# Quantised LoRA linear residual, then token-selected channel mixing with a residual

A Trainium2 kernel in raw Bass, and a series of changes to it. Each change is traced through the code, then its result is given.

The kernel first mixes channels: the experts picked by token, raised by one on the diagonal, become block-diagonal 128 by 128 matrices in `blocks`, and the tensor engine multiplies `x` by them in eight pairs to give z. The weight of each of four units goes through LoRA addition, normalization, a quantization against the codebook thresholds in up to eight jumps, and a correction, with `fixed` carrying the residual's identity; codebooks with more than nine used levels get a full search on the pool engine. Unit weights are turned through PSUM bank 0 and, like z, split into high and low float32r halves. Fifteen full products and two half products then accumulate in PSUM, are copied out by the scalar engine and stored by the sync engine. Every cross-engine order is a hand-written semaphore count, and the vector and pool engines also wait on their own step counts.

## The reference

~~~python
import numpy as np
import jax
import jax.numpy as jnp
def _softmax(x, axis=-1):
    return jax.nn.softmax(x, axis=axis)
def _gelu(x):
    return jax.nn.gelu(x, approximate=True)
def _silu(x):
    return jax.nn.silu(x)
def _sigmoid(x):
    return jax.nn.sigmoid(x)
def _layernorm(x, axis=-1, eps=1e-05):
    m = jnp.mean(x, axis=axis, keepdims=True)
    v = jnp.var(x, axis=axis, keepdims=True)
    return (x - m) / jnp.sqrt(v + eps)
def _scatter_add(tgt, idx, src, axis=0):
    return tgt.at[idx].add(src)
def _segment_sum(src, seg, n):
    return jax.ops.segment_sum(src, seg, n)
kernel_name = 'mk_cond_resid_d2_seqx_r8_1b612b'
def setup_inputs(seed: int=0):
    np.random.seed(seed)
    _w = jnp.asarray
    def _rec_inputs():
        import jax
        import jax.numpy as jnp
        _rk = jax.random.key(seed)
        x = -0.000125 + 0.9999 * jax.random.normal(jax.random.fold_in(_rk, 1), (64, 32, 512), jnp.float32)
        _lenS = 32 - jax.random.randint(jax.random.fold_in(_rk, 7), (64,), 0, max(1, 32 // 4) + 1, jnp.int32)
        _lenS2 = 32 - jax.random.randint(jax.random.fold_in(_rk, 8), (64,), 0, max(1, 32 // 4) + 1, jnp.int32)
        condB_codebook = -0.0625 + 0.715345 * jax.random.normal(jax.random.fold_in(_rk, 11), (64,), jnp.float32)
        itok_B_0_15 = jax.random.randint(jax.random.fold_in(_rk, 12), (64,), 0, 16, jnp.int32)
        return (x, condB_codebook, itok_B_0_15)
    x, condB_codebook, itok_B_0_15 = _rec_inputs()
    def _L0_cond_setup():
        import jax, jax.numpy as jnp
        import numpy as np
        GROUP = 128
        LORA_ALPHA = 32.0
        LORA_RANK = 64
        key = jax.random.key(seed)
        k1, k2, k3, k4 = jax.random.split(key, 4)
        O, I = (512, 512)
        x = jax.random.normal(k1, (4, 256, I), dtype=jnp.float32)
        weight = jax.random.normal(k2, (O, I), dtype=jnp.float32) * 0.02
        wg = weight.reshape(O, I // GROUP, GROUP)
        scale_log = jnp.log(jnp.clip(jnp.max(jnp.abs(wg), axis=2, keepdims=True), 1e-05))
        codebook = jnp.array([-1.0, -0.25, 0.0, 1.0], dtype=jnp.float32)
        lora_A = jax.random.normal(k3, (LORA_RANK, I), dtype=jnp.float32) * 0.02
        lora_B = jax.random.normal(k4, (O, LORA_RANK), dtype=jnp.float32) * 0.02
        return {'x': x, 'weight': weight, 'scale_log': scale_log, 'codebook': codebook, 'lora_A': lora_A, 'lora_B': lora_B}
    _L0_cond_all = _L0_cond_setup()
    _L0_cond_in = {k: v for k, v in _L0_cond_all.items() if k in ('weight', 'scale_log', 'lora_A', 'lora_B')}
    del _L0_cond_all
    def _L1_cond_setup():
        import jax, jax.numpy as jnp
        import numpy as np
        B, C, T = (64, 32, 512)
        S, D = (16, 32)
        key = jax.random.key(seed)
        k1, k2, k3 = jax.random.split(key, 3)
        x = jax.random.normal(k1, (B, C, T), dtype=jnp.float32)
        condition = jax.random.randint(k2, (B,), 0, S, dtype=jnp.int64)
        bound = float(np.sqrt(6.0 / C))
        weights = jax.random.uniform(k3, (S, C, D), dtype=jnp.float32, minval=-bound, maxval=bound)
        return {'x': x, 'condition': condition, 'weights': weights}
    _L1_cond_all = _L1_cond_setup()
    _L1_cond_in = {k: v for k, v in _L1_cond_all.items() if k in ('weights',)}
    del _L1_cond_all
    return {'x': x, 'condB_codebook': condB_codebook, 'itok_B_0_15': itok_B_0_15, 'L0_cond_weight': _L0_cond_in['weight'], 'L0_cond_scale_log': _L0_cond_in['scale_log'], 'L0_cond_lora_A': _L0_cond_in['lora_A'], 'L0_cond_lora_B': _L0_cond_in['lora_B'], 'L1_cond_weights': _L1_cond_in['weights']}
def reference(x, condB_codebook, itok_B_0_15, L0_cond_weight, L0_cond_scale_log, L0_cond_lora_A, L0_cond_lora_B, L1_cond_weights):
    import jax
    import jax.numpy as jnp
    def _L0_cond_ref(x, weight, scale_log, codebook, lora_A, lora_B):
        import jax, jax.numpy as jnp
        import numpy as np
        GROUP = 128
        LORA_ALPHA = 32.0
        LORA_RANK = 64
        O, I = weight.shape
        lora_delta = lora_B @ lora_A * (LORA_ALPHA / LORA_RANK)
        cb = codebook / jnp.clip(jnp.max(jnp.abs(codebook)), 1e-08)
        scale = jnp.exp(scale_log)
        wg = (weight + lora_delta).reshape(O, I // GROUP, GROUP)
        normalized = wg / scale
        thresholds = (cb[:-1] + cb[1:]) * 0.5
        idx = jnp.searchsorted(thresholds, normalized, side='left')
        quantized = cb[idx]
        w = jax.lax.stop_gradient(quantized - normalized) + normalized
        w_q = (w * scale).reshape(O, I)
        w_eff = w_q + lora_delta
        return x @ w_eff.T
    def _L1_cond_ref(x, condition, weights):
        import jax, jax.numpy as jnp
        import numpy as np
        B, C, T = (64, 32, 512)
        S, D = (16, 32)
        W = weights[condition]
        return jnp.einsum('bct,bcd->bdt', x, W)
    x = x + _L0_cond_ref(x, L0_cond_weight, L0_cond_scale_log, condB_codebook, L0_cond_lora_A, L0_cond_lora_B)
    x = x + _L1_cond_ref(x, itok_B_0_15, L1_cond_weights)
    return x
_drawn_inputs = setup_inputs
def setup_inputs(seed=0):
    import zlib
    import numpy as np
    out = dict(_drawn_inputs(seed))
    spreads = {}
    factors = {}
    for name, (base, spread) in spreads.items():
        noise = np.random.default_rng([zlib.crc32(name.encode()), seed]).standard_normal(out[name].shape)
        drawn = base * np.exp(spread * noise) if base else spread * noise
        out[name] = jnp.asarray(drawn.astype(out[name].dtype))
    for name, factor in factors.items():
        out[name] = (out[name] * factor).astype(out[name].dtype)
    return out
~~~

## The kernel

This version passes the check below.

~~~python
from contextlib import ExitStack
import concourse.bass as bass
from concourse import mybir
ALU = mybir.AluOpType
ACT = mybir.ActivationFunctionType
F32 = mybir.dt.float32
F32R = mybir.dt.float32r
I32 = mybir.dt.int32
AX_X = mybir.AxisListType.X
P = 128
BIG = 1.5e38
SLOTS = 8
LORA_SCALE = 32.0 / 64.0
LOG2E = 1.4426950408889634
LN2_HI = 0.693359375
LN2_LO = -2.12194440e-4
ROUND = 1.5 * 2.0 ** 23 + 127.0
EXP_COEFFS = [1 / 5040.0, 1 / 720.0, 1 / 120.0, 1 / 24.0, 1 / 6.0, 0.5, 1.0]
B, C, T, O, R, L, NE = 64, 32, 512, 512, 64, 64, 16
PB = P // C
RT = B * C // P
OC = O // P
G = T // P
PAIRS = RT // 2
NB = 4
N_OUT = OC * NB
WARM_UP = 10
N_BANKS = 8
TURN_BANK = 0
LORA_BANKS = (0, 1, 6, 7)
Z_SLOTS = 3
FIRST_Z_BANK = 2
OUT_BANKS = (1, 2, 3, 4)
LAST_BANKS = (6, 7)
def build(nc, x, codebook, tokens, weight, scale_log, lora_a, lora_bt, experts, out):
    x_rows = x.rearrange("(r p) t -> p r t", p=P)
    with ExitStack() as ctx:
        def sb(name, shape, dt=F32):
            return ctx.enter_context(nc.sbuf_tensor(name, shape, dt))
        def sem(name):
            return ctx.enter_context(nc.semaphore(name))
        x_sb = sb("x_sb", [P, RT, T])
        w_sb = sb("w_sb", [P, OC, T])
        la_sb = sb("la_sb", [R, T])
        lbt_sb = sb("lbt_sb", [R, O])
        slog = sb("slog", [P, OC * G])
        cb_raw = sb("cb_raw", [P, L])
        tok_sb = sb("tok_sb", [P, 1], I32)
        pick = sb("pick", [P, C * C])
        turned_pick = sb("turned_pick", [P, C, 2 * RT])
        blocks = sb("blocks", [P, RT, P])
        ident = sb("ident", [P, P])
        minus_ident = sb("minus_ident", [P, P], F32R)
        cb = sb("cb", [P, L])
        half_cb = sb("half_cb", [P, L])
        cbmax = sb("cbmax", [P, 2])
        tree = sb("tree", [P, L + 1])
        used = sb("used", [P, L])
        unused = sb("unused", [P, L])
        level = sb("level", [P, L])
        held = sb("held", [P, L + 1])
        step = sb("step", [P, L])
        slot_step = sb("slot_step", [P, L])
        step_up = sb("step_up", [P, L])
        key = sb("key", [P, L])
        match = sb("match", [P, SLOTS + 1, L])
        top = sb("top", [P, SLOTS])
        top_step = sb("top_step", [P, SLOTS])
        base = sb("base", [P, 1])
        count = sb("count", [P, 1])
        few = sb("few", [P, 1])
        count_i = sb("count_i", [P, 1], I32)
        warm_sb = sb("warm_sb", [P, 1])
        NSC = OC * G
        e_x = sb("e_x", [P, NSC])
        e_t = sb("e_t", [P, NSC])
        e_k = sb("e_k", [P, NSC])
        e_r = sb("e_r", [P, NSC])
        e_2k = sb("e_2k", [P, NSC])
        e_p = sb("e_p", [P, 2, NSC])
        scale = sb("scale", [P, OC, G])
        rscale = sb("rscale", [P, OC, G])
        delta = sb("delta", [P, OC, T])
        wg = sb("wg", [P, OC, T])
        norm = sb("norm", [P, OC, T])
        fixed = wg
        jump = sb("jump", [P, 3, T])
        acc = sb("acc", [P, T])
        eff = sb("eff", [P, 2, T])
        one_level = sb("one_level", [P, 2])
        search = sb("search", [P, 2, T])
        m_hi = sb("m_hi", [P, OC, T], F32R)
        m_lo = sb("m_lo", [P, OC, T], F32R)
        z_hi = sb("z_hi", [P, G, RT * P], F32R)
        z_lo = sb("z_lo", [P, G, RT * P], F32R)
        out_sb = x_sb
        ps = ctx.enter_context(nc.psum_tensor("ps", [P, N_BANKS, T], F32))
        lora_a_in = sem("lora_a_in")
        lora_b_in = sem("lora_b_in")
        slog_in = sem("slog_in")
        cb_in = sem("cb_in")
        tok_in = sem("tok_in")
        w_in = [sem(f"w_in{u}") for u in range(OC)]
        x_in = [sem(f"x_in{i}") for i in range(PAIRS)]
        pick_in = sem("pick_in")
        pick_raised = sem("pick_raised")
        pick_turned = sem("pick_turned")
        blocks_ready = sem("blocks_ready")
        pool_block_ready = sem("pool_block_ready")
        pool_step = sem("pool_step")
        ident_ready = sem("ident_ready")
        blocks_clear = sem("blocks_clear")
        minus_ready = sem("minus_ready")
        lora_ready = sem("lora_ready")
        delta_ready = sem("delta_ready")
        levels_counted = sem("levels_counted")
        scaled = sem("scaled")
        wg_ready = [sem(f"wg_ready{u}") for u in range(OC)]
        normed = [sem(f"normed{u}") for u in range(OC)]
        fixed_made = sem("fixed_made")
        fixed_ready = sem("fixed_ready")
        eff_ready = sem("eff_ready")
        turned = sem("turned")
        m_hi_ready = sem("m_hi_ready")
        m_lo_ready = sem("m_lo_ready")
        z_ready = sem("z_ready")
        z_hi_ready = sem("z_hi_ready")
        z_less_hi = sem("z_less_hi")
        z_lo_ready = sem("z_lo_ready")
        warm = sem("warm")
        out_ready = sem("out_ready")
        out_copied = sem("out_copied")
        last_copied = sem("last_copied")
        stored = sem("stored")
        dve_step = sem("dve_step")
        search_step = sem("search_step")
        level_read = sem("level_read")
        HN = T // 2
        def z_banks(p):
            first = FIRST_Z_BANK + 2 * (p % Z_SLOTS)
            return slice(first, first + 2)
        def z_bank(r):
            return ps[:, FIRST_Z_BANK + 2 * (r // 2 % Z_SLOTS) + r % 2].rearrange("p (g n) -> p g n", g=G)
        def pair(zz, p):
            return zz[:, :, 2 * p * P:2 * (p + 1) * P].rearrange("t g (s n) -> t s g n", s=2)
        def out_bank(n):
            return ps[:, OUT_BANKS[n % len(OUT_BANKS)]]
        def own_block(q):
            return blocks[q * C:(q + 1) * C, :, q * C:(q + 1) * C]
        def turned_block(q):
            return turned_pick[q * C:(q + 1) * C, :, 0:RT].rearrange("p d r -> p r d")
        turn_bank = ps[:, TURN_BANK].rearrange("p (g o) -> p g o", g=G)
        block = ctx.enter_context(nc.Block())
        @block.sync
        def _(sp):
            sp.dma_start(tok_sb[:], tokens.rearrange("(p o) -> p o", o=1)).then_inc(tok_in, 16)
            sp.dma_start(slog[:], scale_log).then_inc(slog_in, 16)
            def load_x(i):
                sp.dma_start(x_sb[:, 2 * i:2 * i + 2], x_rows[:, 2 * i:2 * i + 2]).then_inc(x_in[i], 16)
            def load_w(u):
                sp.dma_start(w_sb[:, u], weight[u * P:(u + 1) * P]).then_inc(w_in[u], 16)
            sp.wait_ge(tok_in, 16)
            load_x(0)
            load_w(0)
            load_x(1)
            load_x(2)
            load_w(1)
            load_x(3)
            load_x(4)
            load_w(2)
            load_w(3)
            load_x(5)
            load_x(6)
            load_x(7)
            for n in range(N_OUT - 1):
                u, b = n // NB, n % NB
                sp.wait_ge(out_copied, n + 1)
                sp.dma_start(out[u * P:(u + 1) * P, b * T:(b + 1) * T], out_sb[:, n]).then_inc(stored, 16)
            for half in range(2):
                sp.wait_ge(last_copied, half + 1)
                at = (NB - 1) * T + half * HN
                sp.dma_start(out[(OC - 1) * P:OC * P, at:at + HN],
                             out_sb[:, N_OUT - 1, half * HN:(half + 1) * HN]).then_inc(stored, 16)
            sp.wait_ge(stored, 16 * (N_OUT + 1))
        @block.gpsimd
        def _(pool):
            done = [0]
            def run(ins):
                done[0] += 1
                ins.then_inc(pool_step, 1)
                return done[0]
            def need(n):
                pool.wait_ge(pool_step, n)
            need(run(nc.gpsimd.memset(ident[:], 0.0)))
            nc.gpsimd.affine_select(out=ident[:], in_=ident[:], compare_op=ALU.not_equal, fill=1.0, base=0,
                                    pattern=[[-1, P]], channel_multiplier=1).then_inc(ident_ready, 1)
            nc.gpsimd.memset(blocks[:], 0.0).then_inc(blocks_clear, 1)
            pool.wait_ge(tok_in, 16)
            nc.gpsimd.indirect_dma_start(pick[:], None, experts, bass.IndirectOffsetOnAxis(ap=tok_sb[:, 0:1], axis=0)
                                         ).then_inc(pick_in, 16)
            pool.wait_ge(pick_in, 16)
            diagonal = pick[:, 0:C * C:C + 1]
            nc.gpsimd.tensor_scalar(diagonal, diagonal, 1.0, None, ALU.add).then_inc(pick_raised, 1)
            pool.wait_ge(blocks_clear, 1)
            pool.wait_ge(pick_turned, 1)
            nc.gpsimd.tensor_copy(own_block(1), turned_block(1)).then_inc(pool_block_ready, 1)
            pool.wait_ge(pool_block_ready, 1)
            searched = [0]
            def search_all(u):
                first = searched[0]
                searched[0] += 1 + 4 * L + 2 * G
                pool.wait_ge(normed[u], 1)
                nc.gpsimd.memset(search[:, 1], 0.0).then_inc(search_step, 1)
                pool.wait_ge(search_step, first + 1)
                with pool.Fori(0, L) as k:
                    nc.gpsimd.tensor_copy(one_level[:, 0:1], tree[:, bass.ds(k, 1)]).then_inc(search_step, 1)
                    nc.gpsimd.tensor_copy(one_level[:, 1:2], step[:, bass.ds(k, 1)]).then_inc(search_step, 1)
                    pool.wait_ge(search_step, k * 4 + (first + 3))
                    pool.sem_inc(level_read, 1)
                    nc.gpsimd.tensor_scalar(search[:, 0], norm[:, u], one_level[:, 0:1], one_level[:, 1:2],
                                            ALU.is_gt, ALU.mult).then_inc(search_step, 1)
                    pool.wait_ge(search_step, k * 4 + (first + 4))
                    nc.gpsimd.tensor_tensor(search[:, 1], search[:, 1], search[:, 0], ALU.add
                                            ).then_inc(search_step, 1)
                    pool.wait_ge(search_step, k * 4 + (first + 5))
                    pool.sem_inc(level_read, 1)
                for g in range(G):
                    group = slice(g * P, (g + 1) * P)
                    nc.gpsimd.tensor_scalar(search[:, 0, group], search[:, 1, group], scale[:, u, g:g + 1], None,
                                            ALU.mult).then_inc(search_step, 1)
                pool.wait_ge(search_step, first + 1 + 4 * L + G)
                for g in range(G):
                    group = slice(g * P, (g + 1) * P)
                    nc.gpsimd.tensor_tensor(fixed[:, u, group], fixed[:, u, group], search[:, 0, group], ALU.add
                                            ).then_inc(search_step, 1)
                pool.wait_ge(search_step, searched[0])
            def add_identity(u):
                pool.wait_ge(fixed_made, u + 1)
                own = fixed[:, u, u * P:(u + 1) * P]
                need(run(nc.gpsimd.tensor_tensor(own, own, ident[:], ALU.add)))
            pool.wait_ge(levels_counted, 1)
            used_levels = pool.value_load(count_i[0:1, 0:1], min_val=1, max_val=L)
            add_identity(0)
            with pool.If(used_levels > SLOTS + 1):
                search_all(0)
            pool.sem_inc(fixed_ready, 1)
            for u in range(1, OC):
                add_identity(u)
            with pool.If(used_levels > SLOTS + 1):
                for u in range(1, OC):
                    search_all(u)
            pool.sem_inc(fixed_ready, OC - 1)
        @block.scalar
        def _(act):
            act.dma_start(cb_raw[:], codebook.rearrange("(o l) -> o l", o=1).broadcast_to([P, L])
                          ).then_inc(cb_in, 16)
            act.dma_start(lbt_sb[:], lora_bt).then_inc(lora_b_in, 16)
            act.dma_start(la_sb[:], lora_a).then_inc(lora_a_in, 16)
            act.wait_ge(ident_ready, 1)
            nc.scalar.activation(warm_sb[:], ident[:, 0:1], ACT.Copy).then_inc(warm, 1)
            nc.scalar.activation(minus_ident[:], ident[:], ACT.Copy, scale=-1.0).then_inc(minus_ready, 1)
            for u in range(OC):
                act.wait_ge(lora_ready, u + 1)
                nc.scalar.activation(delta[:, u], ps[:, LORA_BANKS[u]], ACT.Copy, scale=LORA_SCALE
                                     ).then_inc(delta_ready, 1)
            act.wait_ge(blocks_clear, 1)
            act.wait_ge(pick_turned, 1)
            for q in (2, 3):
                nc.scalar.activation(own_block(q), turned_block(q), ACT.Copy).then_inc(blocks_ready, 1)
            def high_z(p):
                act.wait_ge(z_ready, p + 1)
                nc.scalar.activation(pair(z_hi, p), ps[:, z_banks(p)].rearrange("t s (g n) -> t s g n", g=G), ACT.Copy
                                     ).then_inc(z_hi_ready, 1)
            def low_z(p):
                act.wait_ge(z_less_hi, p + 1)
                nc.scalar.activation(pair(z_lo, p), ps[:, z_banks(p)].rearrange("t s (g n) -> t s g n", g=G), ACT.Copy
                                     ).then_inc(z_lo_ready, 1)
            def normalize(u):
                act.wait_ge(scaled, 1)
                act.wait_ge(wg_ready[u], 1)
                for g in range(G):
                    group = slice(g * P, (g + 1) * P)
                    last = nc.scalar.activation(norm[:, u, group], wg[:, u, group], ACT.Copy, scale=rscale[:, u, g:g + 1])
                last.then_inc(normed[u], 1)
            def high_m(u):
                act.wait_ge(turned, u + 1)
                nc.scalar.activation(m_hi[:, u].rearrange("p (g o) -> p g o", g=G), turn_bank, ACT.Copy
                                     ).then_inc(m_hi_ready, 1)
            def copy_out(n):
                act.wait_ge(out_ready, n + 1)
                nc.scalar.activation(out_sb[:, n], out_bank(n), ACT.Copy).then_inc(out_copied, 1)
            for p in range(PAIRS):
                high_z(p)
                if p > 0:
                    low_z(p - 1)
            high_m(0)
            low_z(PAIRS - 1)
            for n in range(N_OUT - 1):
                copy_out(n)
                if n % NB == 2 and n // NB + 1 < OC:
                    high_m(n // NB + 1)
            for half in range(2):
                act.wait_ge(out_ready, N_OUT + half)
                nc.scalar.activation(out_sb[:, N_OUT - 1, half * HN:(half + 1) * HN], ps[:, LAST_BANKS[half], 0:HN],
                                     ACT.Copy).then_inc(last_copied, 1)
        @block.tensor
        def _(pe):
            pe.wait_ge(ident_ready, 1)
            for _ in range(WARM_UP):
                nc.tensor.matmul(ps[:, FIRST_Z_BANK, 0:P], ident[:], ident[:], start=True, stop=True)
            def lora(u):
                nc.tensor.matmul(ps[:, LORA_BANKS[u]], lbt_sb[:, u * P:(u + 1) * P], la_sb[:], start=True, stop=True
                                 ).then_inc(lora_ready, 1)
            def make_z(p):
                pe.wait_ge(x_in[p], 16)
                pe.wait_ge(blocks_clear, 1)
                pe.wait_ge(blocks_ready, PB - 1)
                pe.wait_ge(pool_block_ready, 1)
                if p == Z_SLOTS - 1:
                    pe.wait_ge(delta_ready, OC)
                if p >= Z_SLOTS:
                    pe.wait_ge(z_lo_ready, p - Z_SLOTS + 1)
                for r in (2 * p, 2 * p + 1):
                    for g in range(G):
                        last = nc.tensor.matmul(z_bank(r)[:, g], x_sb[:, r, g * P:(g + 1) * P], blocks[:, r],
                                                start=(g == 0), stop=False, skip_group_check=True)
                last.then_inc(z_ready, 1)
            def less_high(p):
                pe.wait_ge(z_hi_ready, p + 1)
                for r in (2 * p, 2 * p + 1):
                    last = nc.tensor.matmul(z_bank(r), minus_ident[:], z_hi[:, :, r * P:(r + 1) * P],
                                            start=False, stop=True, skip_group_check=True)
                last.then_inc(z_less_hi, 1)
            def turn(u):
                if u == 0:
                    pe.wait_ge(delta_ready, 1)
                else:
                    pe.wait_ge(m_lo_ready, u)
                for g in range(G):
                    pe.wait_ge(eff_ready, u * G + g + 1)
                    last = nc.tensor.transpose(turn_bank[:, g, :], eff[:, u % 2, g * P:(g + 1) * P], ident[:])
                last.then_inc(turned, 1)
            def accumulate(dst, u, n_cols):
                k = 0
                for mm, zz in ((m_hi, z_lo), (m_hi, z_hi), (m_lo, z_hi)):
                    if mm is m_lo:
                        pe.wait_ge(m_lo_ready, u + 1)
                    for g in range(G):
                        last = nc.tensor.matmul(dst, mm[:, u, g * P:(g + 1) * P], zz[:, g, n_cols],
                                                start=(k == 0), stop=(k == 3 * G - 1))
                        k += 1
                last.then_inc(out_ready, 1)
            def product(n):
                u, b = n // NB, n % NB
                pe.wait_ge(m_hi_ready, u + 1)
                if n == 0:
                    pe.wait_ge(delta_ready, OC)
                    pe.wait_ge(z_lo_ready, 2)
                if n == 1:
                    pe.wait_ge(z_lo_ready, PAIRS)
                if n >= len(OUT_BANKS):
                    pe.wait_ge(out_copied, n - len(OUT_BANKS) + 1)
                accumulate(out_bank(n), u, slice(b * T, (b + 1) * T))
            pe.wait_ge(lora_b_in, 16)
            pe.wait_ge(lora_a_in, 16)
            for u in range(OC):
                lora(u)
            pe.wait_ge(minus_ready, 1)
            for p in range(PAIRS):
                make_z(p)
                if p > 0:
                    less_high(p - 1)
            turn(0)
            less_high(PAIRS - 1)
            for n in range(N_OUT - 1):
                product(n)
                if n % NB == 2 and n // NB + 1 < OC:
                    turn(n // NB + 1)
            for half in range(2):
                at = (NB - 1) * T + half * HN
                accumulate(ps[:, LAST_BANKS[half], 0:HN], OC - 1, slice(at, at + HN))
        @block.vector
        def _(dve):
            done = [0]
            def run(ins):
                done[0] += 1
                ins.then_inc(dve_step, 1)
                return done[0]
            def need(n):
                dve.wait_ge(dve_step, n)
            V = nc.vector
            dve.wait_ge(slog_in, 16)
            a = run(V.tensor_scalar(e_x[:], slog[:], -87.0, 88.0, ALU.max, ALU.min))
            dve.wait_ge(cb_in, 16)
            b = run(V.tensor_reduce(cbmax[:, 0:1], cb_raw[:], AX_X, ALU.max, apply_absolute_value=True))
            need(a)
            a = run(V.tensor_scalar(e_t[:], e_x[:], LOG2E, ROUND, ALU.mult, ALU.add))
            need(b)
            b = run(V.tensor_scalar(cbmax[:, 1:2], cbmax[:, 0:1], 1e-8, None, ALU.max))
            need(a)
            a = run(V.tensor_scalar(e_k[:], e_t[:], ROUND, None, ALU.subtract))
            need(b)
            b = run(V.reciprocal(cbmax[:, 0:1], cbmax[:, 1:2]))
            need(a)
            a = run(V.scalar_tensor_tensor(e_r[:], e_k[:], -LN2_HI, e_x[:], ALU.mult, ALU.add))
            need(b)
            b = run(V.tensor_scalar(half_cb[:], cb_raw[:], cbmax[:, 0:1], 0.5, ALU.mult, ALU.mult))
            need(a)
            a = run(V.scalar_tensor_tensor(e_r[:], e_k[:], -LN2_LO, e_r[:], ALU.mult, ALU.add))
            run(V.memset(tree[:, 0:1], -BIG))
            run(V.memset(tree[:, L:L + 1], BIG))
            run(V.memset(held[:, 0:1], 0.0))
            need(b)
            b = run(V.tensor_tensor(tree[:, 1:L], half_cb[:, 0:L - 1], half_cb[:, 1:L], ALU.add))
            run(V.tensor_scalar(cb[:], cb_raw[:], cbmax[:, 0:1], None, ALU.mult))
            run(V.tensor_scalar(e_2k[:].bitcast(I32), e_t[:].bitcast(I32), 23, None, ALU.logical_shift_left))
            need(a)
            a = run(V.tensor_scalar(e_p[:, 0], e_r[:], EXP_COEFFS[0], None, ALU.mult))
            n_exp = 1
            s = L // 4
            while s >= 1:
                nodes, low, high = tree[:, s:L:2 * s], tree[:, 0:L:2 * s], tree[:, 2 * s:L + 1:2 * s]
                need(b)
                b = run(V.tensor_tensor(nodes, nodes, low, ALU.max))
                need(a)
                a = run(V.scalar_tensor_tensor(e_p[:, n_exp % 2], e_p[:, (n_exp - 1) % 2], EXP_COEFFS[n_exp],
                                               e_r[:], ALU.add, ALU.mult))
                n_exp += 1
                need(b)
                b = run(V.tensor_tensor(nodes, nodes, high, ALU.min))
                s //= 2
            need(b)
            b = run(V.tensor_tensor(used[:], tree[:, 0:L], tree[:, 1:L + 1], ALU.is_lt))
            need(a)
            a = run(V.scalar_tensor_tensor(e_p[:, n_exp % 2], e_p[:, (n_exp - 1) % 2], EXP_COEFFS[n_exp],
                                           e_r[:], ALU.add, ALU.mult))
            need(b)
            k1 = run(V.tensor_scalar(key[:], used[:], 2 * BIG, -BIG, ALU.mult, ALU.add))
            b = run(V.tensor_scalar(unused[:], used[:], -1.0, 1.0, ALU.mult, ALU.add))
            b2 = run(V.tensor_tensor(level[:], used[:], cb[:], ALU.mult))
            need(k1)
            k1 = run(V.tensor_tensor(key[:], key[:], tree[:, 0:L], ALU.min))
            c = run(V.tensor_reduce(count[:], used[:], AX_X, ALU.add))
            need(b2)
            b = run(V.tensor_tensor_scan(held[:, 1:L + 1], unused[:], level[:], 0.0, ALU.mult, ALU.add))
            need(k1)
            k1 = run(V.max(top[:], key[:]))
            need(c)
            c = run(V.tensor_scalar(few[:], count[:], float(SLOTS + 1), None, ALU.is_le))
            need(b)
            b = run(V.tensor_tensor(step[:], held[:, 1:L + 1], held[:, 0:L], ALU.subtract))
            dve.wait_ge(pick_raised, 1)
            V.transpose(turned_pick[:].rearrange("p d r -> p (d r)"), pick[:]).then_inc(pick_turned, 1)
            scale_flat = scale[:].rearrange("p u g -> p (u g)")
            a = run(V.scalar_tensor_tensor(scale_flat, e_p[:, n_exp % 2], 1.0, e_2k[:], ALU.add, ALU.mult))
            need(max(b, c))
            b = run(V.tensor_scalar(slot_step[:], step[:], few[:, 0:1], None, ALU.mult))
            need(a)
            V.reciprocal(rscale[:].rearrange("p u g -> p (u g)"), scale_flat).then_inc(scaled, 1)
            need(b)
            b = run(V.scalar_tensor_tensor(step_up[:], tree[:, 0:L], -BIG, slot_step[:], ALU.is_gt, ALU.mult))
            dve.wait_ge(blocks_clear, 1)
            dve.wait_ge(pick_turned, 1)
            V.tensor_copy(own_block(0), turned_block(0)).then_inc(blocks_ready, 1)
            run(V.scalar_tensor_tensor(match[:, SLOTS], tree[:, 0:L], -BIG, slot_step[:], ALU.is_equal, ALU.mult,
                                       accum_out=base[:]))
            need(max(b, k1))
            for s in range(SLOTS):
                slots_known = run(V.scalar_tensor_tensor(match[:, s], key[:], top[:, s:s + 1], step_up[:],
                                                         ALU.is_equal, ALU.mult, accum_out=top_step[:, s:s + 1]))
            V.tensor_copy(count_i[:], count[:]).then_inc(levels_counted, 1)
            def of_groups(scales):
                return scales.rearrange("p (g o) -> p g o", o=1).broadcast_to([P, G, P])
            def add_lora(u):
                dve.wait_ge(w_in[u], 16)
                dve.wait_ge(delta_ready, u + 1)
                V.tensor_tensor(wg[:, u], w_sb[:, u], delta[:, u], ALU.add).then_inc(wg_ready[u], 1)
            def normalize(u):
                dve.wait_ge(wg_ready[u], 1)
                dve.wait_ge(scaled, 1)
                V.tensor_tensor(norm[:, u].rearrange("p (g i) -> p g i", g=G),
                                wg[:, u].rearrange("p (g i) -> p g i", g=G), of_groups(rscale[:, u]), ALU.mult
                                ).then_inc(normed[u], 1)
            def make_fixed(u):
                dve.wait_ge(normed[u], 1)
                V.tensor_tensor(fixed[:, u], wg[:, u], delta[:, u], ALU.add).then_inc(fixed_made, 1)
            def low_m(u):
                dve.wait_ge(m_hi_ready, u + 1)
                V.tensor_tensor(m_lo[:, u].rearrange("p (g o) -> p g o", g=G), turn_bank,
                                m_hi[:, u].bitcast(F32).rearrange("p (g o) -> p g o", g=G),
                                ALU.subtract).then_inc(m_lo_ready, 1)
            def quantize(u, between):
                dve.wait_ge(normed[u], 1)
                def step_over(s):
                    return run(V.tensor_scalar(jump[:, s % 3], norm[:, u], top[:, s:s + 1], top_step[:, s:s + 1],
                                               ALU.is_gt, ALU.mult))
                j = step_over(0)
                ahead = step_over(1)
                need(j)
                a = run(V.scalar_tensor_tensor(acc[:], jump[:, 0], base[:, 0:1], norm[:, u], ALU.add, ALU.subtract))
                for s in range(1, SLOTS):
                    now = max(ahead, a)
                    if s + 1 < SLOTS:
                        ahead = step_over(s + 1)
                    if s in between:
                        between[s]()
                    need(now)
                    a = run(V.tensor_tensor(acc[:], acc[:], jump[:, s % 3], ALU.add))
                dve.wait_ge(fixed_ready, u + 1)
                if u >= 2:
                    dve.wait_ge(turned, u - 1)
                need(a)
                for g in range(G):
                    group = slice(g * P, (g + 1) * P)
                    V.scalar_tensor_tensor(eff[:, u % 2, group], acc[:, group], scale[:, u, g:g + 1],
                                           fixed[:, u, group], ALU.mult, ALU.add).then_inc(eff_ready, 1)
            add_lora(0)
            normalize(0)
            need(slots_known)
            quantize(0, {1: lambda: make_fixed(0)})
            for u in range(1, OC):
                add_lora(u)
            for u in range(1, OC):
                normalize(u)
            for u in range(1, OC):
                make_fixed(u)
            quantize(1, {3: lambda: low_m(0)})
            quantize(2, {3: lambda: low_m(1)})
            quantize(3, {3: lambda: low_m(2)})
            low_m(3)
def kernel(**inputs):
    import numpy as np
    import concourse.bacc as bacc
    from concourse.bass_utils import run_bass_kernel_spmd
    tokens = np.asarray(inputs["itok_B_0_15"]).reshape(RT, PB).T
    laid = {
        "x": np.asarray(inputs["x"]).reshape(B * C, T),
        "codebook": inputs["condB_codebook"],
        "tokens": np.concatenate([tokens, tokens], axis=1).reshape(P),
        "weight": inputs["L0_cond_weight"],
        "scale_log": np.asarray(inputs["L0_cond_scale_log"]).reshape(OC, P, G).transpose(1, 0, 2).reshape(P, OC * G),
        "lora_a": inputs["L0_cond_lora_A"],
        "lora_bt": np.asarray(inputs["L0_cond_lora_B"]).T,
        "experts": np.asarray(inputs["L1_cond_weights"]).transpose(0, 2, 1).reshape(NE, C * C),
    }
    nc = bacc.Bacc("TRN2", target_bir_lowering=False, num_devices=1)
    arrays, args = {}, []
    for name in laid:
        a = np.ascontiguousarray(laid[name])
        arrays[f"in_{name}"] = a
        args.append(nc.dram_tensor(f"in_{name}", a.shape, mybir.dt.from_np(a.dtype), kind="ExternalInput").ap())
    args.append(nc.dram_tensor("out_0", (O, B * C), F32, kind="ExternalOutput").ap())
    build(nc, *args)
    r = run_bass_kernel_spmd(nc, [arrays], core_ids=[0])
    return np.asarray(r.results[0]["out_0"]).T.reshape(B, C, O)
~~~

## The check

Each version is built for the chip and then run in the instruction-level simulator with its race detector on. The run must end, and the outputs must be finite and agree with the reference within bounds. A version can fail by a data race (a PSUM bank conflict among them), a semaphore race, a deadlock, NaN or inf, wrong values, a read of memory that it has not written, or a refusal by the build. The simulator fills memory that was never written with NaN and refuses most reads of bytes that still belong to an earlier tile.

## Change 1, to the kernel above

~~~diff
--- before.py
+++ after.py
@@ -25,6 +25,7 @@
 NB = 4
 N_OUT = OC * NB
 WARM_UP = 10
+TURN0_AFTER = 6
 N_BANKS = 8
 TURN_BANK = 0
 LORA_BANKS = (0, 1, 6, 7)
@@ -83,7 +84,7 @@
         delta = sb("delta", [P, OC, T])
         wg = sb("wg", [P, OC, T])
         norm = sb("norm", [P, OC, T])
-        fixed = wg
+        fixed = sb("fixed", [P, OC, T])
         jump = sb("jump", [P, 3, T])
         acc = sb("acc", [P, T])
         eff = sb("eff", [P, 2, T])
@@ -118,6 +119,7 @@
         wg_ready = [sem(f"wg_ready{u}") for u in range(OC)]
         normed = [sem(f"normed{u}") for u in range(OC)]
         fixed_made = sem("fixed_made")
+        identity_added = sem("identity_added")
         fixed_ready = sem("fixed_ready")
         eff_ready = sem("eff_ready")
         turned = sem("turned")
@@ -161,6 +163,7 @@
                 sp.dma_start(w_sb[:, u], weight[u * P:(u + 1) * P]).then_inc(w_in[u], 16)
             sp.wait_ge(tok_in, 16)
             load_x(0)
+            sp.wait_ge(pick_in, 16)
             load_w(0)
             load_x(1)
             load_x(2)
@@ -234,22 +237,22 @@
                     nc.gpsimd.tensor_tensor(fixed[:, u, group], fixed[:, u, group], search[:, 0, group], ALU.add
                                             ).then_inc(search_step, 1)
                 pool.wait_ge(search_step, searched[0])
-            def add_identity(u):
+            def complete(u):
                 pool.wait_ge(fixed_made, u + 1)
                 own = fixed[:, u, u * P:(u + 1) * P]
-                need(run(nc.gpsimd.tensor_tensor(own, own, ident[:], ALU.add)))
+                nc.gpsimd.tensor_tensor(own, own, ident[:], ALU.add).then_inc(identity_added, 1)
+                pool.wait_ge(identity_added, u + 1)
             pool.wait_ge(levels_counted, 1)
             used_levels = pool.value_load(count_i[0:1, 0:1], min_val=1, max_val=L)
-            add_identity(0)
             with pool.If(used_levels > SLOTS + 1):
-                search_all(0)
-            pool.sem_inc(fixed_ready, 1)
-            for u in range(1, OC):
-                add_identity(u)
-            with pool.If(used_levels > SLOTS + 1):
-                for u in range(1, OC):
+                for u in range(OC):
+                    complete(u)
                     search_all(u)
-            pool.sem_inc(fixed_ready, OC - 1)
+                    pool.sem_inc(fixed_ready, 1)
+            with pool.If(used_levels <= SLOTS + 1):
+                for u in range(OC):
+                    complete(u)
+                    pool.sem_inc(fixed_ready, 1)
         @block.scalar
         def _(act):
             act.dma_start(cb_raw[:], codebook.rearrange("(o l) -> o l", o=1).broadcast_to([P, L])
@@ -293,12 +296,17 @@
                 high_z(p)
                 if p > 0:
                     low_z(p - 1)
-            high_m(0)
+                if p == TURN0_AFTER:
+                    high_m(0)
             low_z(PAIRS - 1)
             for n in range(N_OUT - 1):
+                if n % NB == NB - 1:
+                    high_m(n // NB + 1)
                 copy_out(n)
-                if n % NB == 2 and n // NB + 1 < OC:
-                    high_m(n // NB + 1)
+                if n == 0:
+                    normalize(2)
+                if n == NB:
+                    normalize(3)
             for half in range(2):
                 act.wait_ge(out_ready, N_OUT + half)
                 nc.scalar.activation(out_sb[:, N_OUT - 1, half * HN:(half + 1) * HN], ps[:, LAST_BANKS[half], 0:HN],
@@ -340,11 +348,13 @@
                     pe.wait_ge(eff_ready, u * G + g + 1)
                     last = nc.tensor.transpose(turn_bank[:, g, :], eff[:, u % 2, g * P:(g + 1) * P], ident[:])
                 last.then_inc(turned, 1)
-            def accumulate(dst, u, n_cols):
+            def accumulate(dst, u, n_cols, next_u=None):
                 k = 0
                 for mm, zz in ((m_hi, z_lo), (m_hi, z_hi), (m_lo, z_hi)):
                     if mm is m_lo:
                         pe.wait_ge(m_lo_ready, u + 1)
+                        if next_u is not None:
+                            turn(next_u)
                     for g in range(G):
                         last = nc.tensor.matmul(dst, mm[:, u, g * P:(g + 1) * P], zz[:, g, n_cols],
                                                 start=(k == 0), stop=(k == 3 * G - 1))
@@ -360,7 +370,8 @@
                     pe.wait_ge(z_lo_ready, PAIRS)
                 if n >= len(OUT_BANKS):
                     pe.wait_ge(out_copied, n - len(OUT_BANKS) + 1)
-                accumulate(out_bank(n), u, slice(b * T, (b + 1) * T))
+                turns = b == NB - 1 and u + 1 < OC
+                accumulate(out_bank(n), u, slice(b * T, (b + 1) * T), u + 1 if turns else None)
             pe.wait_ge(lora_b_in, 16)
             pe.wait_ge(lora_a_in, 16)
             for u in range(OC):
@@ -370,12 +381,11 @@
                 make_z(p)
                 if p > 0:
                     less_high(p - 1)
-            turn(0)
+                if p == TURN0_AFTER:
+                    turn(0)
             less_high(PAIRS - 1)
             for n in range(N_OUT - 1):
                 product(n)
-                if n % NB == 2 and n // NB + 1 < OC:
-                    turn(n // NB + 1)
             for half in range(2):
                 at = (NB - 1) * T + half * HN
                 accumulate(ps[:, LAST_BANKS[half], 0:HN], OC - 1, slice(at, at + HN))
@@ -482,8 +492,8 @@
                                 wg[:, u].rearrange("p (g i) -> p g i", g=G), of_groups(rscale[:, u]), ALU.mult
                                 ).then_inc(normed[u], 1)
             def make_fixed(u):
-                dve.wait_ge(normed[u], 1)
-                V.tensor_tensor(fixed[:, u], wg[:, u], delta[:, u], ALU.add).then_inc(fixed_made, 1)
+                V.scalar_tensor_tensor(fixed[:, u], delta[:, u], 2.0, w_sb[:, u], ALU.mult, ALU.add
+                                       ).then_inc(fixed_made, 1)
             def low_m(u):
                 dve.wait_ge(m_hi_ready, u + 1)
                 V.tensor_tensor(m_lo[:, u].rearrange("p (g o) -> p g o", g=G), turn_bank,
@@ -518,15 +528,12 @@
             normalize(0)
             need(slots_known)
             quantize(0, {1: lambda: make_fixed(0)})
-            for u in range(1, OC):
-                add_lora(u)
-            for u in range(1, OC):
-                normalize(u)
-            for u in range(1, OC):
-                make_fixed(u)
-            quantize(1, {3: lambda: low_m(0)})
-            quantize(2, {3: lambda: low_m(1)})
-            quantize(3, {3: lambda: low_m(2)})
+            add_lora(1)
+            normalize(1)
+            make_fixed(1)
+            quantize(1, {1: lambda: low_m(0), 3: lambda: add_lora(2), 4: lambda: make_fixed(2)})
+            quantize(2, {2: lambda: low_m(1), 3: lambda: add_lora(3), 4: lambda: make_fixed(3)})
+            quantize(3, {2: lambda: low_m(2)})
             low_m(3)
 def kernel(**inputs):
     import numpy as np
~~~

The change gives `fixed` its own buffer, moves the turns of units 1 to 3 into `accumulate` and that of unit 0 into the z loop, shifts normalization of units 2 and 3 to the scalar engine, and reorders the pool and vector work. Two things are to be checked: whether the scalar engine's `normalize` calls placed after `copy_out` form no wait cycle with `quantize`, and whether `turn(next_u)` writes `turn_bank` only after `high_m` and `low_m` have read it.

`normalize(2)` follows `copy_out(0)` and waits for `wg_ready[2]`, raised by `add_lora(2)` at step 3 of `quantize(1)`. `copy_out(0)` needs `product(0)`, which needs `m_lo_ready` 1 from `low_m(0)` at step 1 of that `quantize(1)`; `low_m(0)` needs `high_m(0)`, fed by `turn(0)` and the `eff` of `quantize(0)`.

`copy_out(4)` needs `m_lo_ready` 2 from step 2 of `quantize(2)`, and `normalize(3)` needs `wg_ready[3]` from step 3. The pool raises `fixed_ready` unit by unit, and `make_fixed(u)` always precedes the end of `quantize(u)`. Since `quantize(2)` and `quantize(3)` come after the vector work that their `normed` counts depend on, no wait closes a cycle.

`turn(next_u)` stands behind `pe.wait_ge(m_lo_ready, u + 1)`. `low_m(u)` raises that count and itself waits for `m_hi_ready` u + 1, so both readers of bank 0 are done. The open product (n = 3, 7, 11) lies in bank 4. The Trainium skill's page "PSUM — Partial Sum Buffer" confines the clearing of written bits to the bank written, so its partial sum survives.

Verdict: it passes the check.

Result: the version passed the check.

## Change 2, on top of change 1

~~~diff
--- before.py
+++ after.py
@@ -119,7 +119,6 @@
         wg_ready = [sem(f"wg_ready{u}") for u in range(OC)]
         normed = [sem(f"normed{u}") for u in range(OC)]
         fixed_made = sem("fixed_made")
-        identity_added = sem("identity_added")
         fixed_ready = sem("fixed_ready")
         eff_ready = sem("eff_ready")
         turned = sem("turned")
@@ -237,22 +236,22 @@
                     nc.gpsimd.tensor_tensor(fixed[:, u, group], fixed[:, u, group], search[:, 0, group], ALU.add
                                             ).then_inc(search_step, 1)
                 pool.wait_ge(search_step, searched[0])
-            def complete(u):
+            def add_identity(u):
                 pool.wait_ge(fixed_made, u + 1)
                 own = fixed[:, u, u * P:(u + 1) * P]
-                nc.gpsimd.tensor_tensor(own, own, ident[:], ALU.add).then_inc(identity_added, 1)
-                pool.wait_ge(identity_added, u + 1)
+                need(run(nc.gpsimd.tensor_tensor(own, own, ident[:], ALU.add)))
             pool.wait_ge(levels_counted, 1)
             used_levels = pool.value_load(count_i[0:1, 0:1], min_val=1, max_val=L)
+            add_identity(0)
             with pool.If(used_levels > SLOTS + 1):
-                for u in range(OC):
-                    complete(u)
+                search_all(0)
+            pool.sem_inc(fixed_ready, 1)
+            for u in range(1, OC):
+                add_identity(u)
+            with pool.If(used_levels > SLOTS + 1):
+                for u in range(1, OC):
                     search_all(u)
-                    pool.sem_inc(fixed_ready, 1)
-            with pool.If(used_levels <= SLOTS + 1):
-                for u in range(OC):
-                    complete(u)
-                    pool.sem_inc(fixed_ready, 1)
+            pool.sem_inc(fixed_ready, OC - 1)
         @block.scalar
         def _(act):
             act.dma_start(cb_raw[:], codebook.rearrange("(o l) -> o l", o=1).broadcast_to([P, L])
~~~

The change restores the pool engine's earlier order: `add_identity(0)` and its search first, then `add_identity` for all other units, their searches, and one joint increment of `fixed_ready`. Two things are to be checked: whether `pool_step` counts agree with `need` on either path of the conditionals, and whether every `fixed_made` count awaited by `add_identity` can arrive before `quantize` needs the matching `fixed_ready`.

The memset of `ident` brings `pool_step` to 1, and the four `add_identity` calls bring it to 2, 3, 4 and 5. All of them stand outside the conditionals, and `search_all` counts on `search_step` instead. `need` therefore sees the same counts on either path, and this place holds.

The vector code is that of the version it starts from. `make_fixed(0)` runs inside `quantize(0)`, `make_fixed(1)` before `quantize(1)`, `make_fixed(2)` at step 4 of `quantize(1)`, and `make_fixed(3)` at step 4 of `quantize(2)`. The pool raises `fixed_ready` to 1 after unit 0, and adds the remaining `OC - 1` only after `add_identity(3)`, which waits for `fixed_made` 4.

The vector engine reaches the end of `quantize(1)` with `fixed_made` at 3 and waits for `fixed_ready` 2. The pool passes `add_identity(1)` and `add_identity(2)`, then waits for the fourth `fixed_made`, which lies in `quantize(2)`, behind the vector engine's wait. Each holds the other. `eff_ready` stays at 4, so the tensor engine waits for 5 in `turn(1)`, and the scalar engine waits in `high_m(1)` for `turned` 2.

Verdict: it deadlocks.

Result: the version deadlocked.

~~~text
DeadlockException: Deadlock detected!
simulate(): machine quiescent with 25 timeline(s) still parked — deadlock:
  core 0 I-1034: parked on SemWait { wait: SyncWait { sync_type: semaphore, id: 139, ant_name: Some("fixed_ready"), wait_mode: sem_ge_imm, wait_value: Some(2), wait_reg: None }, receive_overhead_ns: 11 }
  core 0 I-187: parked on SemWait { wait: SyncWait { sync_type: semaphore, id: 138, ant_name: Some("fixed_made"), wait_mode: sem_ge_imm, wait_value: Some(4), wait_reg: None }, receive_overhead_ns: 35 }
  core 0 I-190: parked on DeviceAcquire { device: Engine { engine: Pool, component: WAIT_STAGE }, role: OTHER, parts: DeviceParts { mask: 65535, mode: 0 } }
[cut]
~~~

## Change 3, to the kernel above

~~~diff
--- before.py
+++ after.py
@@ -203,8 +203,7 @@
             nc.gpsimd.tensor_scalar(diagonal, diagonal, 1.0, None, ALU.add).then_inc(pick_raised, 1)
             pool.wait_ge(blocks_clear, 1)
             pool.wait_ge(pick_turned, 1)
-            nc.gpsimd.tensor_copy(own_block(1), turned_block(1)).then_inc(pool_block_ready, 1)
-            pool.wait_ge(pool_block_ready, 1)
+            nc.gpsimd.tensor_copy(own_block(1), turned_block(1)).then_inc(blocks_ready, 1)
             searched = [0]
             def search_all(u):
                 first = searched[0]
~~~

The change makes the pool engine's copy into `own_block(1)` increment `blocks_ready` instead of `pool_block_ready`, and drops the pool's wait after it. Two things are to be checked: whether `blocks_ready` at `PB - 1` guarantees that all four `own_block` copies have finished, and whether every wait on `pool_block_ready` still has an increment that satisfies it.

`blocks_ready` now has four increments: the vector engine's copy into `own_block(0)`, the pool's into `own_block(1)`, and the scalar engine's two into `own_block(2)` and `own_block(3)`. `make_z` waits for `PB - 1` = 3. All four copies are released by the same `pick_turned`, and no line orders the three engines against one another.

The count of 3 can therefore come from the scalar engine's two copies and the pool's, with `own_block(0)` unwritten. It can equally come from one scalar copy, the pool's and the vector engine's, with `own_block(3)` unwritten. The matmul reads `blocks[:, r]` over all 128 partitions, and the wait does not tell which quarter is missing; a late quarter would still hold the memset's zeros. That is a race on the semaphore.

`pe.wait_ge(pool_block_ready, 1)` also remains in `make_z`, while the copy that raised that semaphore now raises another. It stays at 0, a second fault that would hold the tensor engine for ever. The `blocks_ready` wait stands one line earlier, so the ambiguous count is met first.

Verdict: it fails with a semaphore race.

Result: the version failed with a semaphore race.

~~~text
SemaphoreRace: PE (I-432) waits for semaphore $120 blocks_ready >= 3, which can be met by Activation (I-333) (incremented it to 1), Activation (I-334) (incremented it to 2), Pool (I-118) (incremented it to 3) and also by Activation (I-333) (incremented it to 1), Pool (I-118) (incremented it to 3), DVE (I-930) (incremented it to 4): on hardware the wait may pass after either.
~~~
